# A change to a kernel

A Trainium2 kernel in raw Bass. Each change is traced through the code before it is run; then its result is given, and at the end why.

## The inputs

The reference program's inputs, by name, type and shape:

~~~text
x: float32 [8, 256, 256]
ctx_512: float32 [8, 64, 64]
L0_attn_weight: float32 [2, 256]
L0_attn_bias: float32 [256]
L0_attn_decay_value: float32 [2, 1]
L0_xattn_Wq: float32 [256, 256]
L0_xattn_Wkv_expand: float32 [512, 64]
L0_xattn_Wout: float32 [256, 256]
L0_ffn_router_w: float32 [256, 8]
L0_ffn_gate_w: float32 [8, 256, 256]
L0_ffn_up_w: float32 [8, 256, 256]
L0_ffn_down_w: float32 [8, 256, 256]
L0_ffn_shared_gate_w: float32 [256, 256]
L0_ffn_shared_up_w: float32 [256, 256]
L0_ffn_shared_down_w: float32 [256, 256]
L1_attn_W_q: float32 [256, 256]
L1_attn_W_kv: float32 [256, 256]
L1_attn_W_o: float32 [256, 256]
L1_xattn_Wq: float32 [2048, 256]
L1_xattn_w_kc_q: float32 [16, 128, 192]
L1_xattn_w_kc_kv: float32 [16, 128, 64]
L1_xattn_W_qr: float32 [16, 192, 64]
L1_xattn_W_kr: float32 [16, 64, 64]
L1_xattn_Wo: float32 [256, 2048]
L1_ffn_w_gate_up: float32 [2048, 256]
L1_ffn_w_proj: float32 [256, 1024]
~~~

## The kernel

This version passes the check below. Parts that the changes do not touch are left out, as marked.

~~~python
import concourse.bass as bass
from concourse import mybir
from contextlib import ExitStack
import numpy as np
F32, F16, BF16, I32 = mybir.dt.float32, mybir.dt.float16, mybir.dt.bfloat16, mybir.dt.int32
ALU = mybir.AluOpType
ACT = mybir.ActivationFunctionType
AX = mybir.AxisListType
P = 128
NB, S, D = 8, 256, 256
T = S // P
C = D // P
L, DC = 64, 64
# ... lines 14 to 16 left out
NE = 8
KQ, DCQ, R = 128, 192, 64
FH = 1024
# ... lines 20 to 23 left out
LANES = 4
ELANES = 7
NT = (NTOK + NE * (P - 1)) // P
HEADS = 2
NPREP = 8
FW = 768
VW = 2 * HD + 2
# ... lines 31 to 34 left out
ROWS = P // PAIR
# ... lines 36 to 87 left out
TURNS = [(kind, n) for n in range(NPREP) for kind in "hef"]
# ... lines 89 to 93 left out
    def wait_ge(self, sem, value):
        if self.passed.get(sem.num, 0) < value:
            self.q.wait_ge(sem, value)
            self.passed[sem.num] = value
# ... lines 98 to 101 left out
class Plan:
    SHARED = {"made_pe": ("pm_mm", "pt", "pd", "po", "pb"), "made_act": ("pm_hi", "pt_hi", "ps_hi", "pd_hi", "po_c", "pb_hi"),
              "made_dve": ("pm_dv", "pm_diag", "pm_w", "pm_lo", "pt_lo", "ps_lo", "pd_lo", "pb_lo"),
              "fold_pe": ("hk", "ha", "hw", "hb", "hc"), "fold_act": ("hk_c", "ha_c", "hw_c", "hb_c", "hq_hi", "ho_hi"),
              "fold_dve": ("hq_lo", "ho_lo"), "ternary_dve": ("f_sc", "f_gt"), "table_dve": ("tb_cnt", "tb_tile", "tb_tok"),
              "expert_pe": ("x_t", "x_gu", "x_b", "x_dn"), "expert_act": ("x_t_hi", "x_tan", "x_b_hi", "x_out"),
              "expert_dve": ("x_t_lo", "x_h", "x_b_lo")}
# ... lines 109 to 119 stand in the diff
        for k, (e, _, after, _, _, _) in self.parts.items():
            left[k] = len(after)
            for a in after:
                assert a in self.parts, (k, a)
                then.setdefault(a, []).append(k)
        for k, n in left.items():
            if n == 0:
                waiting[self.parts[k][0]][k] = 0
        bank_end, holder = [0] * n_banks, [None] * n_banks
        starts = {}
        while any(waiting.values()):
            best = None
# ... lines 132 to 145 stand in the diff
                    best = found
            assert best, "no part can start"
            _, k, at = best
            e, length, _, _, banks, until = self.parts[k]
            del waiting[e][k]
# ... lines 151 to 163 left out
            for t in then.get(k, ()):
                left[t] -= 1
                if left[t] == 0:
                    waiting[self.parts[t][0]][t] = max(ends[a] for a in self.parts[t][2])
# ... lines 168 to 174 left out
        self.starts, self.ends = starts, ends
        return max(ends.values())
def lay_plan():
    p = Plan()
    every = range(NB)
    def chain(name, u, g, after, rank, pe=48, hi=60, lo=68, lo_on="DVE"):
# ... lines 181 to 208 left out
    for n in range(3):
        p.add("ps_hi", 0, n, "ACT", (21, 105, 62)[n], [("in_shared", 0, 0)], 0.2)
        p.add("ps_lo", 0, n, "DVE", (17, 122, 70)[n], [("ps_hi", 0, n)], 0.2)
    for n in range(2):
        chain("pd", 0, n, [("in_spec", 0, 0)], 0.3, pe=175)
# ... lines 214 to 220 stand in the diff
    for n, (kind, i) in enumerate(turns):
        rank = 0.5 + 0.25 * n
        freed = [(last_of[turns[n - 2][0]], 0, turns[n - 2][1])] if n > 1 else []
        if kind == "e":
# ... lines 225 to 227 left out
            p.add("eg_lo", 0, i, "DVE", 122, [("eg_hi", 0, i)], rank)
            p.add("ed_hi", 0, i, "ACT", 63, [("in_e", 0, i)] + early, rank)
            p.add("ed_lo", 0, i, "DVE", 76, [("ed_hi", 0, i), ("eg_lo", 0, i)], rank)
        elif kind == "h":
            p.add("ld_h", 0, i, "SP", 360, freed, rank)
            p.add("in_h", 0, i, "AIR", 350, [("ld_h", 0, i)])
            before = [("ho_lo", 0, i - 1)] if i else []
            p.add("hk", 0, i, "PE", 25, [("in_h", 0, i)] + before, rank, 1, ("hk_c", 0, i))
            p.add("hk_c", 0, i, "ACT", 30, [("hk", 0, i)], rank)
            p.add("ha", 0, i, "PE", 190, [("in_h", 0, i)] + before, rank, 2, ("ha_c", 0, i))
            p.add("ha_c", 0, i, "ACT", 115, [("ha", 0, i)], rank)
            p.add("hw", 0, i, "PE", 55, [("in_h", 0, i)] + before, rank, 1, ("hw_c", 0, i))
            p.add("hw_c", 0, i, "ACT", 60, [("hw", 0, i)], rank)
            p.add("hb", 0, i, "PE", 180, [("ha_c", 0, i)], rank, 1, ("hb_c", 0, i))
            p.add("hb_c", 0, i, "ACT", 60, [("hb", 0, i)], rank)
            p.add("hc", 0, i, "PE", 155, [("hb_c", 0, i), ("hw_c", 0, i), ("hk_c", 0, i)], rank, 1, ("ho_lo", 0, i))
            p.add("hq_hi", 0, i, "ACT", 38, [("hc", 0, i)], rank)
            p.add("hq_lo", 0, i, "DVE", 42, [("hq_hi", 0, i)], rank)
            p.add("ho_hi", 0, i, "ACT", 38, [("hq_lo", 0, i)], rank)
            p.add("ho_lo", 0, i, "DVE", 42, [("ho_hi", 0, i)], rank)
        else:
            p.add("ld_f", 0, i, "SP", 140, freed, rank)
            p.add("in_f", 0, i, "AIR", 350, [("ld_f", 0, i)])
            p.add("f_16", 0, i, "ACT", 82, [("in_f", 0, i)], rank)
            p.add("f_sc", 0, i, "DVE", 160, [("f_16", 0, i)], rank)
            p.add("f_gt", 0, i, "DVE", 183, [("f_sc", 0, i)], rank)
            for n2 in range(4):
                p.add("f_q", 0, 4 * i + n2, "POOL", 164, [("f_q", 0, 4 * i + n2 - 1) if n2 else ("f_gt", 0, i)], rank)
            p.add("fw", 0, i, "PE", 40, [("f_q", 0, 4 * i + 3)], rank, 1, ("fw_c", 0, i))
            p.add("fw_c", 0, i, "ACT", 88, [("fw", 0, i)], rank)
    prepared = [(last_of[k], 0, i) for k, i in turns[-2:]]
    for u in every:
        o = u - LANES if u >= LANES else None
        k = u + 0.0
        def old(name, g=0):
            return (name, o, g) if o is not None else None
# ... lines 264 to 279 left out
        p.add("res", u, 0, "DVE", 69, [("proj", u, 0), ("xb", u, 0)], k)
        norm(u, 0, k)
        chain("turn", u, 1, [("ln_x", u, 0)], k)
        chain("q", u, 0, [("turn_lo", u, 1), ("pt_lo", 0, 0), old("proj", 2)], k, pe=136)
        p.add("max", u, 0, "PE", 100, [("q_lo", u, 0), ("kv_bd", u, 0)], k, 4, [("max_v", u, g) for g in range(4)])
        for g in range(4):
            p.add("max_v", u, g, "DVE", 69, [("max", u, 0)], k)
        p.add("mt", u, 0, "PE", 34, [("max_v", u, 3)], k, 1, ("mt_c", u, 0))
        p.add("mt_c", u, 0, "ACT", 36, [("mt", u, 0)], k)
        p.add("sc", u, 0, "PE", 310, [("mt_c", u, 0), ("kv_vlo", u, 0)], k, 4, [("ex_f", u, g) for g in range(4)])
        for g in range(4):
            two = ("pv", u, g - 2) if g > 1 else None
            p.add("ex_h", u, g, "ACT", 60, [("sc", u, 0), two], k)
            p.add("ex_f", u, g, "ACT", 60, [("ex_h", u, g), ("ex_l", u, g - 1) if g else old("in_sent")], k)
            p.add("ex_l", u, g, "POOL", 118, [("ex_f", u, g), two], k)
            if g % 2 == 0:
                p.add("pv", u, g, "PE", 44, [("ex_l", u, g)], k, 1, ("of", u, g // 2))
            else:
                p.add("pv", u, g, "PE", 44, [("ex_l", u, g), ("pv", u, g - 1)], k)
                p.add("of", u, g // 2, "DVE", 70, [("pv", u, g)], k)
        chain("ot", u, 0, [("of", u, 0), ("of", u, 1)], k)
        p.add("proj", u, 1, "PE", 136, [("ot_lo", u, 0), ("pt_lo", 0, 1)], k, 1, ("res", u, 1))
        p.add("res", u, 1, "DVE", 69, [("proj", u, 1)], k)
        norm(u, 1, k)
        chain("turn", u, 2, [("ln_x", u, 1)], k)
        p.add("rt", u, 0, "PE", 40, [("turn_lo", u, 2), ("ps_lo", 0, 0)], k - 0.5, 1, ("rt_top", u, 0))
# ... lines 306 to 309 left out
        before = [("rk_seen", u - 1, 0)] if u else []
# ... lines 311 to 323 left out
        p.add("res", u, 2, "DVE", 69, [("proj", u, 2)], late)
        p.add("st_mid", u, 0, "SP", 45, [("res", u, 2)], late)
        p.add("in_mid", u, 0, "AIR", 250, [("st_mid", u, 0)])
    p.add("ld_tab", 0, 0, "SP", 140, [("pv", LANES, 3)], 6)
    p.add("in_tab", 0, 0, "AIR", 250, [("ld_tab", 0, 0)])
    p.add("tb", 0, 0, "PE", 10, [("rk_seen", NB - 1, 0)], 6, 1, ("tb_cnt", 0, 0))
    p.add("tb_cnt", 0, 0, "DVE", 120, [("tb", 0, 0)], 6)
    p.add("tb_tile", 0, 0, "DVE", 600, [("tb_cnt", 0, 0), ("in_tab", 0, 0)], 6)
    p.add("tb_tok", 0, 0, "DVE", 450, [("tb_tile", 0, 0), ("rk_slot", NB - 1, 0)], 22)
    for n in range(NT):
        k = 10 + 0.1 * n
        o = n - ELANES if n >= ELANES else None
        gate = [("tb_tile", 0, 0), ("in_zero", 0, 0)] + [("in_sent", u, 0) for u in every]
        if n < LANES:
            gate += prepared
        p.add("x_ld", n, 0, "SP", 160, gate + ([("x_in_st", o, 0)] if o is not None else []), k)
        p.add("x_in", n, 0, "AIR", 250, [("x_ld", n, 0)])
        chain("x_t", n, 0, [("x_in", n, 0)], k, pe=28, hi=38, lo=42)
        p.add("x_gu", n, 0, "PE", 137, [("x_t_lo", n, 0), ("ed_lo", 0, NE - 1)], k, 1, ("x_h", n, 0))
        p.add("x_tan", n, 0, "ACT", 38, [("x_gu", n, 0)], k)
        p.add("x_h", n, 0, "DVE", 88, [("x_tan", n, 0)], k)
        chain("x_b", n, 0, [("x_h", n, 0)], k, pe=28, hi=38, lo=42)
        p.add("x_dn", n, 0, "PE", 72, [("x_b_lo", n, 0)], k, 1, ("x_out", n, 0))
        p.add("x_out", n, 0, "ACT", 38, [("x_dn", n, 0)], k)
        p.add("x_st", n, 0, "SP", 45, [("x_out", n, 0)], k)
        p.add("x_in_st", n, 0, "AIR", 250, [("x_st", n, 0)])
    for u in range(NB, 2 * NB):
# ... lines 351 to 364 left out
        p.add("kd_lo", u, 0, "POOL", 43, [("kd_hi", u, 0)], k)
        chain("kt", u, 0, [("rope", u, 0), old("sc", 3)], k, pe=20, hi=29, lo=28)
        p.add("res", u, 0, "DVE", 70, [("in_gt", u, 0), ("in", u, 0)], k)
        norm(u, 0, k)
        chain("turn", u, 0, [("ln_x", u, 0)], k)
        for t in range(T):
            p.add("ft", u, t, "PE", 136, [("turn_lo", u, 0), ("pd_lo", 0, 1)], k, 1, ("ft_raw", u, t))
            p.add("ft_sq", u, t, "ACT", 60, [("ft", u, t)], k)
            p.add("ft_raw", u, t, "ACT", 60, [("ft_sq", u, t)], k)
            p.add("ft_n", u, t, "DVE", 62, [("ft_sq", u, t)], k)
        p.add("nr", u, 0, "POOL", 120, [("ft_n", u, 1)], k)
        p.add("nr_k", u, 0, "DVE", 69, [("nr", u, 0), ("ft_raw", u, 1)], k)
        p.add("nr_q", u, 0, "POOL", 128, [("nr", u, 0), ("ft_raw", u, 1)], k + 0.1)
        p.add("nk_hi", u, 0, "ACT", 63, [("nr_k", u, 0)], k)
        p.add("nk_lo", u, 0, "POOL", 117, [("nk_hi", u, 0)], k)
        p.add("cs", u, 0, "PE", 72, [("nk_lo", u, 0)], k, 1, ("cs_x", u, 0))
        p.add("cs_x", u, 0, "DVE", 135, [("cs", u, 0), ("nr_q", u, 0)], k)
        p.add("cs_v", u, 0, "POOL", 148, [("cs_x", u, 0)], k)
        chain("vt", u, 0, [("cs_v", u, 0)], k)
# ... lines 384 to 403 left out
        p.add("proj", u, 2, "PE", 525, [("ot_lo", u, g) for g in range(4)], k, 1, ("res", u, 2))
        p.add("res", u, 2, "DVE", 69, [("proj", u, 2)], k)
        norm(u, 2, k)
        chain("turn", u, 2, [("ln_x", u, 2)], k)
        for g in range(4):
            one = [("hf", u, g - 1)] if g else []
            p.add("gu", u, g, "PE", 180, [("turn_lo", u, 2)] + prepared, k, 2, ("hf", u, g))
            p.add("gu_t", u, g, "ACT", 60, [("gu", u, g)] + one, k)
            p.add("hf", u, g, "DVE", 140, [("gu_t", u, g)] + ([("hf_lo", u, g - 1), ("sq", u, g - 1)] if g else []), k)
            p.add("hf_hi", u, g, "ACT", 63, [("hf", u, g)], k)
            p.add("hf_lo", u, g, "POOL", 120, [("hf_hi", u, g)], k)
            p.add("sq", u, g, "ACT", 63, [("hf", u, g), ("ss", u, g - 1) if g > 1 else None], k)
            if g:
                p.add("ss", u, g, "POOL", 131, [("sq", u, g), ("sq", u, 0)], k)
        p.add("proj", u, 3, "PE", 425, [("hf_lo", u, g) for g in range(4)], k, 1, ("res", u, 3))
        p.add("rm", u, 0, "PE", 80, [("ss", u, 3)], k, 1, ("rm_v", u, 0))
        p.add("rm_v", u, 0, "DVE", 20, [("rm", u, 0)], k)
        p.add("rm_pow", u, 0, "POOL", 75, [("rm_v", u, 0)], k)
# ... lines 422 to 428 stand in the diff
    with ctx:
        program(nc, A, K, out, ctx)
def program(nc, A, K, out, ctx):
# ... lines 432 to 439 left out
    def done(name, u, g=0):
        return says(name), plan.place[(name, u, g)]
    def sb(name, shape, dt=F32):
        return ctx.enter_context(nc.sbuf_tensor(name, shape, dt))
# ... lines 444 to 460 left out
        def back(self, at=0):
# ... lines 462 to 464 left out
    k.nc, k.A, k.K, k.out, k.plan, k.says, k.done = nc, A, K, out, plan, says, done
# ... lines 466 to 472 left out
    k.n_const = sum(name not in late + k.first for name in K)
# ... lines 474 to 503 left out
    for n in range(2):
        W = Box()
        at = wide.at
# ... lines 507 to 563 left out
        B.top, B.first, B.score = (small[:, (NE + m) * T:(NE + m + 1) * T] for m in range(3))
# ... lines 565 to 567 left out
        B.of = B.y
        B.hf = B.y.rearrange("p t n -> p (t n)")
# ... lines 570 to 585 left out
    tab.cnt, tab.nt, tab.ones8, tab.ends = (a.tile([NE]) for n in range(4))
    tab.cnt_i = a.tile([NE], I32)
    tab.begin, tab.last_at, tab.late_by = (a.tile([NE]) for n in range(3))
# ... lines 589 to 613 left out
        def part(at, words, dt=F32):
# ... lines 615 to 641 left out
        B.of = part(3584, 512).rearrange("p (n t e) -> p n t e", n=2, t=T)
        B.hf, B.s1, B.sg = part(2048, 512), part(2560, 512), part(3072, 512)
# ... lines 644 to 654 left out
    k.dma = {n: sem("d_" + n) for n in ("mix", "cross", "const", "shared", "spec", "zero", "tab")}
    for n, many in (("x", LANES), ("ctx", LANES), ("mid", LANES), ("sent", LANES), ("got", LANES), ("row", ELANES), ("made", ELANES), ("stage", 2), ("lane_out", LANES)):
        k.dma[n] = [sem(f"d_{n}{i}") for i in range(many)]
# ... lines 658 to 673 left out
def sync_program(k, sp):
    nc, A, K, kc, dma, done = k.nc, k.A, k.K, k.kc, k.dma, k.done
# ... lines 676 to 711 left out
    def ld_tab(u, g):
        sp.wait_ge(*done("pv", LANES, 3))
        for name in ("tile_no", "expert_no", "region_edges"):
            load(kc[name], K[name][0], dma["tab"])
    def stage_free(kind, i):
        n = k.stage_no[kind, i] - 2
        if n >= 0:
            before, at = TURNS[n]
            sp.wait_ge(*done({"e": "ed_lo", "h": "ho_lo", "f": "fw_c"}[before], 0, at))
# ... lines 721 to 775 left out
    def x_ld(n, g):
        X = k.X[n % ELANES]
        sp.wait_ge(*done("tb_tile", 0))
# ... lines 779 to 781 left out
        if n < LANES:
            for i in (NPREP - 2, NPREP - 1):
                sp.wait_ge(*done("fw_c", 0, i))
                sp.wait_ge(*done("ho_lo", 0, i))
            sp.wait_ge(*done("ed_lo", 0, NE - 1))
# ... lines 787 to 796 left out
    parts = {f.__name__: f for f in (ld_mix, ld_cross, ld_const, ld_shared, ld_spec, ld_zero, ld_tab, ld_e, ld_h, ld_f, ld, ld_ctx, st_mid, x_ld,
# ... lines 798 to 809 left out
def tensor_program(k, pe):
    nc, kc, dma, done, says, lane = k.nc, k.kc, k.dma, k.done, k.says, k.lane
    pre, mm = k.pre, nc.tensor.matmul
    def bank(name, u, g=0, n=0):
        before = k.plan.room[(name, u, g)][n]
        if before:
            pe.wait_ge(*done(*before))
# ... lines 817 to 840 left out
    def pt(u, n):
        pe.wait_ge(dma["mix"], 16 * 9)
# ... lines 843 to 856 left out
    def po(u, g):
        pe.wait_ge(dma["mix"], 16 * 9)
# ... lines 859 to 861 left out
    def pb(u, g):
        pe.wait_ge(*done("po_c", 0))
        b = bank("pb", 0)
        for c in range(C):
            for j in range(C):
                last = mm(b[:, c * D:(c + 1) * D], pre.dftb[:, j, c * P:(c + 1) * P], pre.wot[:, j, :], start=(j == 0), stop=(j == C - 1))
        last.then_inc(says("pb"), 1)
    def hk(u, j):
        pe.wait_ge(*lands(k, "h", j))
        if j:
            pe.wait_ge(*done("ho_lo", 0, j - 1))
        W = k.W[k.stage_no["h", j] % 2]
        flip(bank("hk", 0, j), [(n * DC, R, W.kr[:, n, :]) for n in range(HEADS)]).then_inc(says("hk"), 1)
    def ha(u, j):
        pe.wait_ge(*lands(k, "h", j))
        W = k.W[k.stage_no["h", j] % 2]
        for n in range(HEADS):
            b = bank("ha", 0, j, n)
            for q in range(2):
                last = mm(b[0:96, q * D:(q + 1) * D], W.cq[:, n, q * 96:(q + 1) * 96], W.wq[:, n, :], start=True, stop=True)
        last.then_inc(says("ha"), 1)
    def hw(u, j):
        pe.wait_ge(*lands(k, "h", j))
        W = k.W[k.stage_no["h", j] % 2]
        flip(bank("hw", 0, j), [(n * D + o * P, P, W.wo[:, o, n * KQ:(n + 1) * KQ]) for n in range(HEADS) for o in range(C)]).then_inc(says("hw"), 1)
    def hb(u, j):
        pe.wait_ge(*done("ha_c", 0, j))
        W, b = k.W[k.stage_no["h", j] % 2], bank("hb", 0, j)
# ... lines 890 to 893 left out
    def hc(u, j):
# ... lines 895 to 900 left out
                   start=True, stop=True)
        for n in range(HEADS):
            last = mm(b[n * DC:(n + 1) * DC, D:2 * D], W.ckv[:, n, :], k.t3[:, n * D:(n + 1) * D], start=True, stop=True)
        last.then_inc(says("hc"), 1)
    def fw(u, i):
        pe.wait_ge(*done("f_q", 0, 4 * i + 3))
        W, b = k.W[k.stage_no["f", i] % 2], bank("fw", 0, i)
        view = b[:, :].bitcast(BF16)
        blocks = [(c * 2 * P + j * P, P, W.qa[:, j * D + c * P:j * D + (c + 1) * P]) for c in range(C) for j in range(2)]
        blocks += [(512 + o * P, P, W.qa[:, 512 + o * P:512 + (o + 1) * P]) for o in range(C)]
        flip(view, blocks, BF16).then_inc(says("fw"), 1)
    def turn(u, n):
        B = lane(u)
        if u < NB and n == 0:
            pe.wait_ge(dma["mix"], 16 * 9)
# ... lines 916 to 919 left out
    def ctx(u, g):
        pe.wait_ge(dma["mix"], 16 * 9)
        pe.wait_ge(dma["ctx"][u % LANES], 32 * visit(u))
        flip(bank("ctx", u), [(0, DC, lane(u).ctx)]).then_inc(says("ctx"), 1)
    def kv(u, g):
        B = lane(u)
        pe.wait_ge(*done("ctx_lo", u))
        pe.wait_ge(*done("pt_lo", 0, 2))
# ... lines 928 to 931 left out
    def proj(u, n):
        B = lane(u)
        if u < NB:
            if n == 0:
                pe.wait_ge(*done("turn_lo", u, 0))
                pe.wait_ge(*done("pm_lo", 0))
                last = project(bank("proj", u, n), B.xT, k.w_mix, C)
            elif n == 1:
                pe.wait_ge(*done("ot_lo", u))
                pe.wait_ge(*done("pt_lo", 0, 1))
                last = project(bank("proj", u, n), B.oT, k.w_o0, C)
            else:
                pe.wait_ge(*done("hs_lo", u))
                pe.wait_ge(*done("ps_lo", 0, 2))
                last = project(bank("proj", u, n), B.oT, k.w_sd, C)
        elif n == 1:
            pe.wait_ge(*done("vt_lo", u))
            pe.wait_ge(*done("pb_lo", 0))
            last = project(bank("proj", u, n), B.vT, k.w_o1, C)
        elif n == 2:
            b = bank("proj", u, n)
            for t in range(T):
                for q in range(NP):
                    pe.wait_ge(*done("ot_lo", u, q // 2))
                    at = (q % 2) * S + t * P
# ... lines 957 to 966 left out
    def q(u, g):
        B = lane(u)
        b = None
        if u < NB:
            pe.wait_ge(*done("turn_lo", u, 1))
            pe.wait_ge(*done("pt_lo", 0, 0))
# ... lines 973 to 976 left out
        else:
            pe.wait_ge(*done("turn_lo", u, 1))
            pe.wait_ge(*done("ho_lo", 0, NPREP - 1))
# ... lines 980 to 985 left out
    def max(u, g):
        B = lane(u)
        if u < NB:
            pe.wait_ge(*done("q_lo", u))
            pe.wait_ge(*done("kv_bd", u))
            pe.wait_ge(dma["const"], 16 * k.n_const)
            banks = [bank("max", u, 0, n) for n in range(ROWS)]
            for t in range(T):
                for m in range(C):
                    for n, b in enumerate(banks):
                        rows = slice(n * PAIR, (n + 1) * PAIR)
                        mm(b[:, (t * C + m) * P:(t * C + m + 1) * P], B.qT[0][rows, m, t * P:(t + 1) * P],
                           B.kp[0][rows, m, :, :].rearrange("p j k -> p (j k)"), start=(t == 0 and m == 0), stop=False)
            for b in banks:
                last = mm(b[:, 0:D], kc["identity_bf"], kc["causal_rows"], start=False, stop=True)
        else:
            t, half = g // 2, g % 2
            pe.wait_ge(*done("kt_lo", u))
            b = bank("max", u, g)
            for n in range(4):
                h = 4 * half + n
                pe.wait_ge(*done("q_lo", u, h // 2))
                at = (h % 2) * S + t * P
                last = mm(b[:, n * P:(n + 1) * P], B.qT[0][:, h // 2, at:at + P], B.kvT[0], start=True, stop=True)
        last.then_inc(says("max"), 1)
    def mt(u, g):
        for n in range(4):
            pe.wait_ge(*done("max_v", u, n))
        flip(bank("mt", u), [(t * P, NH, lane(u).mx[:, t, :]) for t in range(T)]).then_inc(says("mt"), 1)
    def sc(u, g):
        B = lane(u)
        pe.wait_ge(*done("mt_c", u))
        if u < NB:
            banks = [bank("sc", u, 0, n) for n in range(ROWS)]
# ... lines 1020 to 1037 left out
    def pv(u, g):
# ... lines 1039 to 1041 left out
        if u < NB:
            pe.wait_ge(*done("kv_vlo", u))
            b = bank("pv", u, g) if g % 2 == 0 else k.bank("pv", u, g - 1)
            for n in range(2):
                h = 2 * g + n
                for t in range(T):
                    at = (t * 4 + h % 4) * VW
# ... lines 1049 to 1052 left out
        else:
            pe.wait_ge(*done("kd_lo", u))
            for n in range(2):
                b = bank("pv", u, g, n)
                for t in range(T):
                    at = t * (P + 2)
# ... lines 1059 to 1062 left out
        last.then_inc(says("pv"), 1)
    def ot(u, g):
        B = lane(u)
        if u < NB:
            for n in range(2):
                pe.wait_ge(*done("of", u, n))
            last = flip(bank("ot", u), [(c * S + s * P, P, B.of[:, c, s * P:(s + 1) * P]) for c in range(C) for s in range(T)])
        else:
            pe.wait_ge(*done("of", u, g))
            last = flip(bank("ot", u, g), [(n * S + t * P, P, B.of[:, n, t, :]) for n in range(2) for t in range(T)])
        last.then_inc(says("ot"), 1)
    def rt(u, g):
        B = lane(u)
        pe.wait_ge(*done("turn_lo", u, 2))
        pe.wait_ge(*done("ps_lo", 0, 0))
# ... lines 1078 to 1097 left out
    def sh(u, m):
        B = lane(u)
        pe.wait_ge(*done("turn_lo", u, 2))
        pe.wait_ge(*done("ps_lo", 0, 1))
# ... lines 1102 to 1106 left out
    def tb(u, g):
        pe.wait_ge(*done("rk_seen", NB - 1))
        mm(bank("tb", 0)[:, 0:NE], kc["all_ones"], k.seen[NB], start=True, stop=True).then_inc(says("tb"), 1)
# ... lines 1110 to 1113 left out
    def expert(n):
        if n not in k.expert_of:
            pe.wait_ge(*done("tb_tile", 0))
            k.expert_of[n] = nc.tensor.value_load(k.tile_exp[0:1, n:n + 1], min_val=0, max_val=NE - 1)
        return k.expert_of[n]
    def x_gu(n, g):
        X = k.X[n % ELANES]
        pe.wait_ge(*done("x_t_lo", n))
        pe.wait_ge(*done("ed_lo", 0, NE - 1))
        e = expert(n)
        b = bank("x_gu", n)
        gu = tuple(w[:, bass.ds(e, 1), :].rearrange("p a n -> p (a n)") for w in k.w_egu)
        for c in range(C):
            last = mm3(b[:, :], cut(X.xT, ALL, slice(c * P, (c + 1) * P)), tuple(w[:, c * 2 * D:(c + 1) * 2 * D] for w in gu), c == 0, c == C - 1)
        last.then_inc(says("x_gu"), 1)
    def x_b(n, g):
        X = k.X[n % ELANES]
        pe.wait_ge(*done("x_h", n))
# ... lines 1132 to 1138 left out
        for c in range(C):
            last = mm3(b[:, 0:D], cut(X.hT, ALL, slice(c * P, (c + 1) * P)), tuple(w[:, c * D:(c + 1) * D] for w in dn), c == 0, c == C - 1)
        last.then_inc(says("x_dn"), 1)
    def ft(u, t):
        B = lane(u)
        pe.wait_ge(*done("turn_lo", u, 0))
        pe.wait_ge(*done("pd_lo", 0, 1))
        b = bank("ft", u, t)
        for c in range(C):
            last = mm3(b[:, :], cut(B.xT, ALL, c, slice(t * P, (t + 1) * P)), cut(k.w_dft, ALL, c, ALL), c == 0, c == C - 1)
        last.then_inc(says("ft"), 1)
    def kt(u, g):
        pe.wait_ge(*done("rope", u))
# ... lines 1152 to 1163 left out
    def vt(u, g):
        pe.wait_ge(*done("cs_v", u))
        flip(bank("vt", u), square(lane(u).qc)).then_inc(says("vt"), 1)
    def gu(u, g):
        B = lane(u)
        pe.wait_ge(*done("turn_lo", u, 2))
        for i in (NPREP - 2, NPREP - 1):
            pe.wait_ge(*done("fw_c", 0, i))
        for half in range(2):
            b = bank("gu", u, g, half)
            for n in range(2):
                for c in range(C):
                    at = half * FH + (2 * g + n) * P
# ... lines 1177 to 1179 left out
            last.then_inc(says("gu"), 1)
# ... lines 1181 to 1189 left out
    parts = {f.__name__: f for f in (pm_mm, pt, pd, po, pb, hk, ha, hw, hb, hc, fw, turn, ctx, kv, proj, q, max, mt, sc, pv, ot, rt, rk, sh, tb,
# ... lines 1191 to 1193 left out
def scalar_program(k, act):
    nc, kc, dma, done, says, lane, bank = k.nc, k.kc, k.dma, k.done, k.says, k.lane, k.bank
# ... lines 1196 to 1224 left out
    def first_made():
        act.wait_ge(*done("pm_lo", 0))
        act.wait_ge(*done("pb_lo", 0))
        for n in range(3):
            act.wait_ge(*done("pt_lo", 0, n))
            act.wait_ge(*done("ps_lo", 0, n))
        for n in range(2):
            act.wait_ge(*done("pd_lo", 0, n))
# ... lines 1233 to 1242 left out
    def hk_c(u, j):
        act.wait_ge(*done("hk", 0, j))
        fn(k.krT, bank("hk", 0, j)[0:R, 0:HEADS * DC], ACT.Copy).then_inc(says("hk_c"), 1)
    def ha_c(u, j):
        act.wait_ge(*done("ha", 0, j))
        for n in range(HEADS):
            last = fn(k.t1[:, n, :, :], bank("ha", 0, j, n)[0:96, :].rearrange("p (q n) -> p q n", q=2), ACT.Copy)
        last.then_inc(says("ha_c"), 1)
    def hw_c(u, j):
        act.wait_ge(*done("hw", 0, j))
        fn(k.t3, bank("hw", 0, j)[:, :], ACT.Copy).then_inc(says("hw_c"), 1)
# ... lines 1254 to 1256 left out
    def hq_hi(u, j):
        act.wait_ge(*done("hc", 0, j))
        at = j * HEADS * DC
        fn(k.w_lq[0][:, :, at:at + HEADS * DC], bank("hc", 0, j)[:, 0:D].rearrange(cn, c=C), ACT.Copy).then_inc(says("hq_hi"), 1)
# ... lines 1261 to 1267 left out
    def fw_c(u, i):
        act.wait_ge(*done("fw", 0, i))
        v = bank("fw", 0, i)[:, :].bitcast(BF16)
        fn(k.w_fgu[:, :, i * 2 * P:(i + 1) * 2 * P], v[:, 0:512].rearrange(cn, c=C), ACT.Copy)
        fn(k.w_fp[:, i, :], v[:, 512:768], ACT.Copy).then_inc(says("fw_c"), 1)
# ... lines 1273 to 1290 left out
    def ctx_hi(u, g):
        act.wait_ge(*done("ctx", u))
        if u >= LANES:
            act.wait_ge(*done("pv", u - LANES, 3))
# ... lines 1295 to 1300 left out
    def kv_vhi(u, g):
        B = lane(u)
        act.wait_ge(*done("kv_klo", u))
        act.wait_ge(dma["const"], 16 * k.n_const)
# ... lines 1305 to 1317 left out
    def mt_c(u, g):
        act.wait_ge(*done("mt", u))
        fn(lane(u).mT[0:NH, :], bank("mt", u)[0:NH, 0:S], ACT.Copy).then_inc(says("mt_c"), 1)
    def scores(u, g):
        return bank("sc", u, g) if u >= NB else bank("sc", u, 0, g)
    def ex_h(u, g):
        act.wait_ge(*done("sc", u, g if u >= NB else 0))
        if g > 1:
            act.wait_ge(*done("pv", u, g - 2))
# ... lines 1327 to 1341 left out
    def rt_gate(u, g):
        B = lane(u)
        act.wait_ge(*done("rt_top", u))
        fn(B.score, B.top, ACT.Tanh, scale=0.5).then_inc(says("rt_gate"), 1)
# ... lines 1346 to 1350 left out
    def hs_hi(u, g):
        B = lane(u)
        act.wait_ge(*done("sh_h", u, 1))
        fn(B.oT[0], B.hf.rearrange(cn, c=C), ACT.Copy).then_inc(says("hs_hi"), 1)
# ... lines 1355 to 1357 left out
    def x_tan(n, g):
        act.wait_ge(*done("x_gu", n))
        fn(k.X[n % ELANES].tmp, bank("x_gu", n)[:, 0:D], ACT.Tanh, scale=0.5).then_inc(says("x_tan"), 1)
# ... lines 1361 to 1366 left out
    def kd_hi(u, g):
        B = lane(u)
        act.wait_ge(*done("rope", u))
        if u >= NB + LANES:
            act.wait_ge(*done("pv", u - LANES, 3))
# ... lines 1372 to 1377 left out
    def ft_sq(u, t):
        act.wait_ge(*done("ft", u, t))
        fn(lane(u).sq[:, t, :], bank("ft", u, t)[:, :], ACT.Square).then_inc(says("ft_sq"), 1)
    def ft_raw(u, t):
        act.wait_ge(*done("ft", u, t))
        fn(lane(u).qk[:, :, t, :], bank("ft", u, t)[:, :].rearrange("p (a n) -> p a n", a=2), ACT.Copy).then_inc(says("ft_raw"), 1)
    def nk_hi(u, g):
        B = lane(u)
        act.wait_ge(*done("nr_k", u))
# ... lines 1387 to 1390 left out
    def gu_t(u, g):
        act.wait_ge(says("gu"), 2 * k.plan.place[("gu", u, g)] - 1)
        if g:
            act.wait_ge(*done("hf", u, g - 1))
        fn(lane(u).sg, bank("gu", u, g, 0)[:, :], ACT.Tanh, scale=0.5).then_inc(says("gu_t"), 1)
    def hf_hi(u, g):
        B = lane(u)
        act.wait_ge(*done("hf", u, g))
        fn(B.hT[0][:, 2 * g:2 * g + 2, :].rearrange("p m n -> p (m n)"), B.hf, ACT.Copy).then_inc(says("hf_hi"), 1)
    def sq(u, g):
        B = lane(u)
        act.wait_ge(*done("hf", u, g))
# ... lines 1403 to 1406 left out
        fn(B.s1 if g else B.ss, B.hf, ACT.Square).then_inc(says("sq"), 1)
    parts = {f.__name__: f for f in (pm_hi, pt_hi, ps_hi, pd_hi, po_c, pb_hi, eg_hi, ed_hi, hk_c, ha_c, hw_c, hb_c, hq_hi, ho_hi, f_16, fw_c, ln_x, turn_hi,
# ... lines 1409 to 1412 left out
def vector_program(k, dve):
    nc, kc, dma, done, says, lane, bank = k.nc, k.kc, k.dma, k.done, k.says, k.lane, k.bank
# ... lines 1415 to 1418 left out
    def pm_dv(u, g):
        dve.wait_ge(dma["mix"], 16 * 9)
# ... lines 1421 to 1438 left out
    def pm_lo(u, g):
        dve.wait_ge(*done("pm_hi", 0))
        rest(k.w_mix[1], pre.pw[0], k.w_mix[0]).then_inc(says("pm_lo"), 1)
    def pt_lo(u, n):
# ... lines 1443 to 1454 left out
        last.then_inc(says("pt_lo"), 1)
    def ps_lo(u, n):
        dve.wait_ge(*done("ps_hi", 0, n))
        w = (k.w_router, k.w_sgu, k.w_sd)[n]
        rest(w[1], pre.raw_s[n], w[0]).then_inc(says("ps_lo"), 1)
    def pd_lo(u, n):
        dve.wait_ge(*done("pd_hi", 0, n))
        hi, lo = cut(k.w_dft, ALL, ALL, slice(n * D, (n + 1) * D))
        rest(lo, bank("pd", 0, n)[:, :].rearrange(cn, c=C), hi).then_inc(says("pd_lo"), 1)
    def pb_lo(u, g):
        dve.wait_ge(*done("pb_hi", 0))
        rest(k.w_o1[1], bank("pb", 0)[:, :].rearrange(cn, c=C), k.w_o1[0]).then_inc(says("pb_lo"), 1)
# ... lines 1467 to 1469 left out
    def ed_lo(u, e):
        dve.wait_ge(*done("ed_hi", 0, e))
        rest(k.w_ed[1][:, e, :], k.W[k.stage_no["e", e] % 2].ed.rearrange("p c n -> p (c n)"), k.w_ed[0][:, e, :]).then_inc(says("ed_lo"), 1)
# ... lines 1473 to 1484 left out
        dve.step(V.tensor_reduce(W.sc32, groups(W.w16), AX.X, ALU.add, apply_absolute_value=True))
# ... lines 1486 to 1505 left out
    def turn_lo(u, n):
        B = lane(u)
        dve.wait_ge(*done("turn_hi", u, n))
        rest(B.xT[1], bank("turn", u, n)[:, :].rearrange(cn, c=C), B.xT[0]).then_inc(says("turn_lo"), 1)
# ... lines 1510 to 1517 left out
    def kv_vlo(u, g):
        B = lane(u)
        dve.wait_ge(*done("kv_vhi", u))
        dve.wait_ge(dma["const"], 16 * k.n_const)
# ... lines 1522 to 1558 left out
    def max_v(u, g):
# ... lines 1560 to 1565 left out
        V.tensor_reduce(o, b, AX.X, ALU.max).then_inc(says("max_v"), 1)
    def of(u, g):
        B = lane(u)
        if u < NB:
            dve.wait_ge(*done("pv", u, 2 * g + 1))
            if g:
                dve.wait_ge(*done("of", u, g - 1))
# ... lines 1573 to 1577 left out
        else:
            dve.wait_ge(*done("pv", u, g))
# ... lines 1580 to 1588 left out
        last.then_inc(says("of"), 1)
# ... lines 1590 to 1602 left out
    def rt_hot(u, g):
# ... lines 1604 to 1607 left out
        dve.wait_ge(dma["const"], 16 * k.n_const)
# ... lines 1609 to 1612 left out
    def rt_xs(u, g):
# ... lines 1614 to 1616 left out
        V.tensor_tensor(B.xs, B.x, B.score.unsqueeze(2).broadcast_to([P, T, D]), ALU.mult).then_inc(says("rt_xs"), 1)
# ... lines 1618 to 1626 left out
    def rk_slot(u, g):
# ... lines 1628 to 1635 left out
        V.tensor_copy(B.slot, B.first).then_inc(says("rk_slot"), 1)
# ... lines 1637 to 1640 left out
    def sh_h(u, m):
        B = lane(u)
        dve.wait_ge(*done("sh_t", u, m))
        swiglu(bank("sh", u, m), B.sg, B.hf[:, m * S:(m + 1) * S]).then_inc(says("sh_h"), 1)
    def tb_cnt(u, g):
        dve.wait_ge(*done("tb", 0))
        dve.wait_ge(*done("pv", LANES, 3))
        dve.step(V.tensor_copy(tab.cnt, bank("tb", 0)[:, 0:NE]))
# ... lines 1649 to 1652 left out
        V.tensor_tensor_scan(tab.ends, tab.ones8, tab.nt, 0.0, ALU.mult, ALU.add).then_inc(says("tb_cnt"), 1)
    def tb_tile(u, g):
        dve.wait_ge(*done("tb_cnt", 0))
# ... lines 1656 to 1676 left out
        V.tensor_copy(k.tile_exp, ex[0:1, :]).then_inc(says("tb_tile"), 1)
    def tb_tok(u, g):
        for v in range(NB):
            dve.wait_ge(*done("rk_slot", v))
        dve.wait_ge(*done("tb_tile", 0))
        begin, last_at, late_by, base = tab.begin, tab.last_at, tab.late_by, kc["region_base"][:, 0, :]
# ... lines 1683 to 1697 left out
        V.tensor_tensor(k.made_at, k.slot_of, tab.r_base, ALU.add).then_inc(says("tb_tok"), 1)
    def x_t_lo(n, g):
        X = k.X[n % ELANES]
        dve.wait_ge(*done("x_t_hi", n))
        rest(X.xT[1], bank("x_t", n)[:, 0:D], X.xT[0]).then_inc(says("x_t_lo"), 1)
    def x_h(n, g):
        X = k.X[n % ELANES]
        dve.wait_ge(*done("x_tan", n))
        swiglu(bank("x_gu", n), X.tmp, X.h).then_inc(says("x_h"), 1)
# ... lines 1707 to 1714 left out
    def ft_n(u, t):
        B = lane(u)
        dve.wait_ge(*done("ft_sq", u, t))
        V.tensor_reduce(B.n2[:, t, :].rearrange("p (a h) -> p a h", a=2), B.sq[:, t, :].rearrange("p (a h k) -> p a h k", a=2, h=NH),
                        AX.X, ALU.add).then_inc(says("ft_n"), 1)
    def nr_k(u, g):
        B = lane(u)
        dve.wait_ge(*done("nr", u))
        for t in range(T):
            dve.wait_ge(*done("ft_raw", u, t))
        v = B.kn.rearrange("p t (h k) -> p t h k", h=NH)
        V.tensor_tensor(v, v, B.rs[:, :, NH:2 * NH].unsqueeze(3).broadcast_to([P, T, NH, 16]), ALU.mult).then_inc(says("nr_k"), 1)
    def cs_x(u, g):
        B, b = lane(u), bank("cs", u)
        dve.wait_ge(*done("cs", u))
        dve.wait_ge(*done("nr_q", u))
# ... lines 1731 to 1740 left out
    def hf(u, g):
        B = lane(u)
        dve.wait_ge(*done("gu_t", u, g))
        dve.step(V.scalar_tensor_tensor(B.sg, B.sg, 1.0, bank("gu", u, g, 0)[:, :], ALU.add, ALU.mult))
        dve.wait_ge(says("gu"), 2 * k.plan.place[("gu", u, g)])
# ... lines 1746 to 1748 left out
        V.tensor_tensor(B.hf, B.sg, bank("gu", u, g, 1)[:, :], ALU.mult).then_inc(says("hf"), 1)
# ... lines 1750 to 1753 left out
    parts = {f.__name__: f for f in (pm_dv, pm_diag, pm_w, pm_lo, pt_lo, ps_lo, pd_lo, pb_lo, eg_lo, ed_lo, hq_lo, ho_lo, f_sc, f_gt, ln, turn_lo,
# ... lines 1755 to 1758 left out
def pool_program(k, pool):
    nc, kc, dma, done, says, lane = k.nc, k.kc, k.dma, k.done, k.says, k.lane
    pre, G = k.pre, nc.gpsimd
    def pm_pow(u, g):
# ... lines 1763 to 1765 left out
        pool.wait_ge(dma["mix"], 16 * 9)
# ... lines 1767 to 1777 left out
    def kv_bd(u, g):
        B = lane(u)
        pool.wait_ge(*done("kv_klo", u))
        pool.wait_ge(dma["const"], 16 * k.n_const)
# ... lines 1782 to 1788 left out
    def xb(u, g):
        B = lane(u)
        pool.wait_ge(dma["mix"], 16 * 9)
# ... lines 1792 to 1795 left out
    def ex_l(u, g):
# ... lines 1797 to 1799 left out
        if g > 1:
            pool.wait_ge(*done("pv", u, g - 2))
        G.tensor_tensor(B.pl[r], B.pf, B.ph[r], ALU.subtract).then_inc(says("ex_l"), 1)
    def rk_send(u, g):
        B = lane(u)
        pool.wait_ge(*done("rk_slot", u))
# ... lines 1806 to 1814 left out
    def gt(u, g):
        B, i = lane(u), u - NB
        opened()
        pool.wait_ge(*done("tb_tok", 0))
# ... lines 1819 to 1823 left out
    def f_q(u, n):
        i, step = n // 4, n % 4
        W, ng = k.W[k.stage_no["f", i] % 2], FW // GRP
        if step:
            pool.wait_ge(*done("f_q", 0, n - 1))
# ... lines 1829 to 1839 left out
        last.then_inc(says("f_q"), 1)
# ... lines 1841 to 1861 left out
    def nr(u, g):
        B = lane(u)
        for t in range(T):
            pool.wait_ge(*done("ft_n", u, t))
        G.tensor_tensor(B.rs, B.n2, k.minus_half[:, 0:1].unsqueeze(2).broadcast_to([P, T, 2 * NH]), ALU.pow).then_inc(says("nr"), 1)
    def nr_q(u, g):
# ... lines 1868 to 1872 left out
        G.tensor_tensor(v, v, B.rs[:, :, 0:NH].unsqueeze(3).broadcast_to([P, T, NH, 16]), ALU.mult).then_inc(says("nr_q"), 1)
# ... lines 1874 to 1905 left out
    parts = {f.__name__: f for f in (pm_pow, ln_pow, kv_bd, xb, ex_l, rk_send, gt, f_q, rope, kd_lo, nr, nr_q, nk_lo, cs_v, hs_lo, hf_lo, ss, rm_pow)}
# ... lines 1907 to 1935 left out
~~~

## The check

Each version is built for the chip and then run in the instruction-level simulator with its race detector on. The run must end, and the outputs must be finite and agree with the reference within bounds. A version can fail by a data race, a semaphore race, a deadlock, NaN or inf, wrong values, a read of memory that it has not written, or a refusal by the build. The simulator fills memory that was never written with NaN and refuses most reads of bytes that still belong to an earlier tile.

## Change 1, to the kernel above

~~~diff
--- before.py
+++ after.py
@@ -109,11 +109,47 @@
     COUNTS = {part: sem for sem, parts in SHARED.items() for part in parts}
     EDGE = {"PE": 20, "ACT": 8, "DVE": 8, "POOL": 10, "SP": 0, "AIR": 0}
     def __init__(self):
-        self.parts, self.order, self.place = {}, {e: [] for e in self.EDGE}, {}
-        self.banks, self.room, self.held = {}, {}, {}
+        self.parts = {}
     def add(self, name, u, g, engine, length, after=(), rank=0.0, banks=0, until=None):
         self.parts[(name, u, g)] = (engine, length, [k for k in after if k], rank, banks, until)
-    def lay(self, n_banks):
+    def settle(self, n_banks, passes):
+        then = {k: [] for k in self.parts}
+        for k, (_, _, after, _, _, _) in self.parts.items():
+            for a in after:
+                then[a].append(k)
+        urgency, best = {k: v[3] for k, v in self.parts.items()}, None
+        for n in range(passes):
+            end = self.lay(n_banks, urgency)
+            if best is None or end < best[0]:
+                best = (end, urgency)
+            urgency = self.as_late(then)
+        return self.lay(n_banks, best[1])
+    def as_late(self, then):
+        left = {k: len(v) for k, v in then.items()}
+        free, begin = {e: 0 for e in self.EDGE}, {}
+        ready = {e: {} for e in self.EDGE}
+        for k, n in left.items():
+            if n == 0:
+                ready[self.parts[k][0]][k] = 0
+        while any(ready.values()):
+            best = None
+            for e, some in ready.items():
+                for k, t in some.items():
+                    at = t + self.EDGE[e] if e == "AIR" else max(t + self.EDGE[e], free[e])
+                    score = (at, -self.ends[k])
+                    if best is None or score < best[0]:
+                        best = (score, k, at)
+            _, k, at = best
+            e, length, after = self.parts[k][:3]
+            del ready[e][k]
+            free[e] = begin[k] = at + length
+            for a in after:
+                left[a] -= 1
+                if left[a] == 0:
+                    ready[self.parts[a][0]][a] = max(begin[t] for t in then[a])
+        return {k: -t for k, t in begin.items()}
+    def lay(self, n_banks, urgency):
+        self.order, self.place, self.banks, self.room, self.held = {e: [] for e in self.EDGE}, {}, {}, {}, {}
         ends, free = {}, {e: 0 for e in self.EDGE}
         waiting = {e: {} for e in self.EDGE}
         left, then = {}, {}
@@ -132,14 +168,14 @@
             for e, ready in waiting.items():
                 found = None
                 for k, t in ready.items():
-                    _, length, _, rank, banks, _ = self.parts[k]
+                    banks = self.parts[k][4]
                     if banks:
                         open_ = sorted(b for b in bank_end if b is not None)
                         if len(open_) < banks:
                             continue
                         t = max(t, open_[banks - 1])
                     at = t if e == "AIR" else max(t, free[e])
-                    score = (at, rank)
+                    score = (at, urgency[k])
                     if found is None or score < found[0]:
                         found = (score, k, at)
                 if found and (best is None or found[0] < best[0]):
@@ -214,7 +250,7 @@
     p.add("po", 0, 0, "PE", 45, [("in_spec", 0, 0), ("in_mix", 0, 0)], 0.3, 1, ("po_c", 0, 0))
     p.add("po_c", 0, 0, "ACT", 60, [("po", 0, 0)], 0.3)
     chain("pb", 0, 0, [("po_c", 0, 0)], 0.3, pe=175)
-    early = [("pm_lo", 0, 0), ("pd_lo", 0, 1), ("pb_lo", 0, 0), ("ps_lo", 0, 2), ("ps_lo", 0, 1), ("ps_lo", 0, 0), ("pt_lo", 0, 2), ("pt_lo", 0, 1),
+    early = [("pm_lo", 0, 0), ("pd_lo", 0, 0), ("pd_lo", 0, 1), ("pb_lo", 0, 0), ("ps_lo", 0, 2), ("ps_lo", 0, 1), ("ps_lo", 0, 0), ("pt_lo", 0, 2), ("pt_lo", 0, 1),
              ("pt_lo", 0, 0)]
     turns = TURNS
     last_of = {"e": "ed_lo", "h": "ho_lo", "f": "fw_c"}
@@ -422,7 +458,7 @@
         p.add("res", u, 3, "DVE", 110, [("rm_pow", u, 0), ("proj", u, 3)], k)
         norm(u, 3, k)
         p.add("st", u, 0, "SP", 45, [("ln_x", u, 3)], k)
-    p.lay(8)
+    p.settle(8, 6)
     return p
 def build(nc, A, K, out):
     ctx = ExitStack()
~~~

### Trace

1. The hunks in order.
- `__init__` keeps only `parts`; `order`, `place`, `banks`, `room`, `held` are made afresh in `lay`.
- `settle` lays the plan six times and re-lays the shortest one.
- `as_late` makes a backward schedule and returns `-begin` per part as urgency.
- `lay` breaks ties of `at` by `urgency[k]` instead of `rank`.
- `early` gains `("pd_lo", 0, 0)`.
- `lay_plan` calls `p.settle(8, 6)`. No tile, shape or operand changes. All five queue orders, the semaphore places and the bank assignment may change.

2. Does repeated laying leave stale state? `lay` resets its five tables on entry, and `ends, free`, `waiting` and `left, then` are local. `self.ends` is set before `as_late` reads it. The final `lay(n_banks, best[1])` recreates the best plan, since the loop is deterministic. The state is clean.

3. Does `then[a].append(k)` fail on an unknown part? The first thing `settle` does is index every `a`; `lay` already asserts the same membership. No new KeyError arises.

4. What does the order have to obey? `lay` guarantees the `after` lists and, for PSUM banks, that the holder's `until` part is laid before the next taker. The engine programs wait by `done(...)`, which uses the new `place`. Counts of one semaphore follow the order of their own engine, so values stay consistent. Any other wait in the code that has no path in `after`, however, was satisfied only by the old tie-breaking: equal `rank`, strict `score < found[0]`, so the part that became ready first or stood first in the dict won. Each such wait now has to be tested.

5. `first_made` waits for `pd_lo` 0 and 1. The old `early` had only `pd_lo` 1. The new entry closes exactly this gap.

6. `gu` waits `fw_c` 6 and 7; `x_ld` also `ho_lo` 6, 7 and `ed_lo` 7. `turns[-2:]` is e7 and f7. `freed` links turn 23 (f7) to turn 21 (h7) and turn 22 (e7) to turn 20 (f6), so `ho_lo` 7 and `fw_c` 6 are ancestors; `ho_lo` 6 comes through `before`. These waits are covered in any order.

7. `ha` and `hw` have no code wait on `ho_lo` j-1, while `hk` has one. If `ha(j)` moves ahead of `hk(j)`, can `ha_c(j)` overwrite `k.t1` while `hb(j-1)` reads it? The plan gives `ha(j)` the edge `before`, so ACT carries `hq_hi(j-1)` ahead of `ha_c(j)`, and `hq_hi` waits for `hc(j-1)`. That count also comes after `hb(j-1)`; the Trainium skill on the tensor engine says matmuls complete in program order. `k.t3` and `k.krT` are protected by the same wait.

8. `tb_tok` waits `rk_slot` for all v, the plan names only `NB - 1`. Could `rk_slot` 6 come after `tb_tok` on DVE? The `x_ld` gate contains every `in_sent`, which makes the earlier slots urgent, and `tb_tile` takes 600 before `tb_tok`. The rank parts' entries are left out, but an inversion looks unlikely.

9. `mt` waits `max_v` 0 to 3, while the plan has `mt` after `max_v` 3 only. In the printed edges `max_v` 0, 1, 2 have no successor; `until` does not enter `then`. In the old order all four had rank k and ready time equal, so 0, 1, 2, 3 was the order. Now `as_late` makes 0 to 2 ready at backward time 0, and gives them a small `begin`, so an urgency near 0, while `max_v` 3 inherits the long tail. `max_v` 3 is picked first. A deadlock needs `max_v` 0 to fall behind a DVE part that depends on `mt` or on a PE part queued behind `mt`, so DVE would have to stay busy until such a part is ready. Possible, not certain.

10. `nr` is tighter. Plan: `p.add("nr", u, 0, "POOL", 120, [("ft_n", u, 1)], k)`. Code: `for t in range(T): pool.wait_ge(*done("ft_n", u, t))`. Likewise `nr_k` waits `ft_raw` 0 and 1, while the plan names only 1. Does anything printed follow `ft_n(u,0)` or `ft_raw(u,0)`? Nothing does.

11. The backward pass on these: `ft_n(u,0)` and `ft_raw(u,0)` for u = 8 to 15 are sinks, ready at 0. The real tail runs through `st`, then `ln_x`, `res` at DVE, so DVE and ACT are free at the start of the backward schedule and take these sinks at once, in descending `ends`. `begin` becomes some hundreds; `ft_sq(u,0)` and `ft(u,0)` follow closely. `ft(8,1)` on the other hand carries nr, nr_k, nk_hi, cs, the attention, proj and the feed-forward. So `urgency` of `ft(8,0)` is far above (later than) that of `ft(8,1)`, and even later than most PE work of every lane.

12. Forward pass: `turn_lo(u,0)` ends and both `ft` become ready together. `ft(u,1)` wins. `ft(u,0)` then starts only when PE has no more urgent part ready at that moment. From the start of `ft(u,1)` to `nr_k(u)` on DVE pass 136 + 60 + 62 + 120 = 378 plus edges. PE has other lanes' blocks: proj 525 and 425, gu 180 each. One proj 2 can fill the window. `ft(u,0)` needs 136 + 60 more before `ft_n(u,0)` stands in DVE's order.

13. The outcome where it is late: DVE order is `nr_k(u)`, ..., `ft_n(u,0)`. DVE halts at `nr_k`, waiting for `nr`; POOL halts at `nr`, waiting for `ft_n(u,0)`, which stands behind `nr_k` on DVE. That is a cycle. ACT offers a second one: `ft_raw(u,0)` behind `nk_hi(u)`, which waits `nr_k`, which waits `ft_raw(u,0)`.

14. Could `settle` escape by keeping pass 0, the rank order? Only if none of five refined passes is shorter. Leaving out two real dependencies makes the refined lengths look shorter, so a refined pass is likely to be kept.

15. The exact order cannot be formed, as lines 151 to 163, lines 168 to 174 and several plan entries are left out. The missing edges themselves are printed. First in rank is the `ft_n(u,0)` / `nr` / `nr_k` cycle; the `max_v` inversion comes next; races come last. The `early` edge repairs one of this kind only. The forecast is a deadlock, with real doubt whether idle slots on PE let `ft(u,0)` slip in each time.

Verdict before the run: it deadlocks (chance of passing: 37 in 100).

### Result

The version failed with a data race.

~~~text
RaceCondition: Single-core race (core 0)
READ(c_identity) without proper synchronization with prior op WRITE(c_identity) that updates d_mix to 48, but this READ only waited on d_mix >= 0. The prior op is SDMA packets on HWDGE queue of SP (qSPDynamicHW) engines 0,1,2,3,4,5,6,7,8,9,10,11,12,13,14,15 (#10 on engine 0).
Prior Instruction I-59 :  SP DMACopy out=[dt.float32@c_identity_set:[[128, 128], [1, 128]]] in=[dt.float32@const_identity_set:[[128, 128], [1, 128]]] queue=qSPDynamicHW mode=Copy oob_is_err=True cce_op=AluOpType.bypass single_packet=False ant_dge_precooked=True  update:S[d_mix]+=16
Current Instruction I-725 :  PE Matmult out=[dt.float32@bank2_set:[[512, 64], [1, 64]]] in=[dt.float32@c_identity_set:[[128, 64], [1, 64]], dt.float32@wide_set+15760:[[20320, 64], [1, 64]]] start_tensor_calc=True stop_tensor_calc=True is_transpose=True tile_size=(64, 64) tile_position=(0, 0) 
~~~

## Trying a fix

The identity load I-59 raises `d_mix` to 48. The PE transpose I-725 reads `c_identity` having waited on `d_mix` only for 0. Its 64 by 64 input in `wide_set` and 64-column output fit the first `flip` of `hk`: `R` and `DC` are 64. `hk` waits for `lands(k, "h", j)`, and its plan edges name only `in_h` and `ho_lo`. Under rank, some earlier PE part likely waited for `16 * 9` first; `score = (at, urgency[k])` can put `hk` ahead. The repair needs that wait and an `in_mix` edge, so that SP cannot stall before the load. `hw` flips likewise; `fw` likely reads `identity_bf`, for which `max` waits on const. Other order-dependent waits are printed for `mt`, `of`, `nr`, `nr_k` and `tb_tok`, likely also `nr_q`; their plan edges are completed, and `max`, whose plan line is left out, gets its edges too in case they are missing.

~~~diff
--- before.py
+++ after.py
@@ -269,9 +269,9 @@
             p.add("in_h", 0, i, "AIR", 350, [("ld_h", 0, i)])
             before = [("ho_lo", 0, i - 1)] if i else []
-            p.add("hk", 0, i, "PE", 25, [("in_h", 0, i)] + before, rank, 1, ("hk_c", 0, i))
+            p.add("hk", 0, i, "PE", 25, [("in_h", 0, i), ("in_mix", 0, 0)] + before, rank, 1, ("hk_c", 0, i))
             p.add("hk_c", 0, i, "ACT", 30, [("hk", 0, i)], rank)
             p.add("ha", 0, i, "PE", 190, [("in_h", 0, i)] + before, rank, 2, ("ha_c", 0, i))
             p.add("ha_c", 0, i, "ACT", 115, [("ha", 0, i)], rank)
-            p.add("hw", 0, i, "PE", 55, [("in_h", 0, i)] + before, rank, 1, ("hw_c", 0, i))
+            p.add("hw", 0, i, "PE", 55, [("in_h", 0, i), ("in_mix", 0, 0)] + before, rank, 1, ("hw_c", 0, i))
             p.add("hw_c", 0, i, "ACT", 60, [("hw", 0, i)], rank)
             p.add("hb", 0, i, "PE", 180, [("ha_c", 0, i)], rank, 1, ("hb_c", 0, i))
@@ -333,5 +333,5 @@
             else:
                 p.add("pv", u, g, "PE", 44, [("ex_l", u, g), ("pv", u, g - 1)], k)
-                p.add("of", u, g // 2, "DVE", 70, [("pv", u, g)], k)
+                p.add("of", u, g // 2, "DVE", 70, [("pv", u, g), ("of", u, 0) if g > 1 else None], k)
         chain("ot", u, 0, [("of", u, 0), ("of", u, 1)], k)
         p.add("proj", u, 1, "PE", 136, [("ot_lo", u, 0), ("pt_lo", 0, 1)], k, 1, ("res", u, 1))
@@ -366,5 +366,5 @@
     p.add("tb_cnt", 0, 0, "DVE", 120, [("tb", 0, 0)], 6)
     p.add("tb_tile", 0, 0, "DVE", 600, [("tb_cnt", 0, 0), ("in_tab", 0, 0)], 6)
-    p.add("tb_tok", 0, 0, "DVE", 450, [("tb_tile", 0, 0), ("rk_slot", NB - 1, 0)], 22)
+    p.add("tb_tok", 0, 0, "DVE", 450, [("tb_tile", 0, 0)] + [("rk_slot", v, 0) for v in every], 22)
     for n in range(NT):
         k = 10 + 0.1 * n
@@ -409,7 +409,7 @@
             p.add("ft_raw", u, t, "ACT", 60, [("ft_sq", u, t)], k)
             p.add("ft_n", u, t, "DVE", 62, [("ft_sq", u, t)], k)
-        p.add("nr", u, 0, "POOL", 120, [("ft_n", u, 1)], k)
-        p.add("nr_k", u, 0, "DVE", 69, [("nr", u, 0), ("ft_raw", u, 1)], k)
-        p.add("nr_q", u, 0, "POOL", 128, [("nr", u, 0), ("ft_raw", u, 1)], k + 0.1)
+        p.add("nr", u, 0, "POOL", 120, [("ft_n", u, t) for t in range(T)], k)
+        p.add("nr_k", u, 0, "DVE", 69, [("nr", u, 0)] + [("ft_raw", u, t) for t in range(T)], k)
+        p.add("nr_q", u, 0, "POOL", 128, [("nr", u, 0)] + [("ft_raw", u, t) for t in range(T)], k + 0.1)
         p.add("nk_hi", u, 0, "ACT", 63, [("nr_k", u, 0)], k)
         p.add("nk_lo", u, 0, "POOL", 117, [("nk_hi", u, 0)], k)
@@ -459,4 +459,9 @@
         norm(u, 3, k)
         p.add("st", u, 0, "SP", 45, [("ln_x", u, 3)], k)
+    for u in range(2 * NB):
+        p.parts[("mt", u, 0)][2].extend(("max_v", u, g) for g in range(4))
+        if u >= NB:
+            for g in range(4):
+                p.parts[("max", u, g)][2].extend(("q_lo", u, 2 * (g % 2) + n) for n in range(2))
     p.settle(8, 6)
     return p
@@ -904,4 +909,5 @@
         last.then_inc(says("pb"), 1)
     def hk(u, j):
+        pe.wait_ge(dma["mix"], 16 * 9)
         pe.wait_ge(*lands(k, "h", j))
         if j:
@@ -918,4 +924,5 @@
         last.then_inc(says("ha"), 1)
     def hw(u, j):
+        pe.wait_ge(dma["mix"], 16 * 9)
         pe.wait_ge(*lands(k, "h", j))
         W = k.W[k.stage_no["h", j] % 2]
@@ -940,4 +947,5 @@
         last.then_inc(says("hc"), 1)
     def fw(u, i):
+        pe.wait_ge(dma["const"], 16 * k.n_const)
         pe.wait_ge(*done("f_q", 0, 4 * i + 3))
         W, b = k.W[k.stage_no["f", i] % 2], bank("fw", 0, i)
~~~

PE now waits for all nine mix loads before the first flip in `hk` or `hw`, whichever comes first, and the plan keeps that wait satisfiable. The added edges follow waits in the engine programs, or a likely one in `nr_q`, and remove the inversions named in steps 9 to 13. The const wait in `fw` has no plan edge and relies on `ld_const` coming early on SP. Dependencies in left-out lines may still be missing, so a second fault is quite possible. Chance of passing: 52 in 100.

The patched version passed the check.

The run confirms that the patched version passes; it was not run on a chip. The patch cures the race. `hk` and `hw` give up starting before all nine mix loads have landed. Neither wait can be counted on to stand in for the other, since no printed edge puts `hk` and `hw` of one head group in order. No run tested the other hunks alone: the const wait in `fw`, the edges for `max` and `nr_q`, and which PE part waited earlier under rank are guesses at left-out lines. The body of `flip` is left out too, so that `hw` reads `c_identity` is taken from the shared helper.

## Why change 1 failed

A plan edge only orders parts when the queues are laid and issues no wait; on the chip, a semaphore wait orders a read after a DMA's write, and a wait passed earlier on the same queue covers later instructions there. Before the change an earlier PE part, likely one such as `po`, supplied it; in the changed order none did ahead of I-725. The Trainium skill on DMA says only the full semaphore count means data has landed; a chip could therefore transpose through an unlanded identity.

The trace in hindsight. Step 4 went wrong by narrowing the search: "Each such wait now has to be tested." It considered waits lacking a plan edge, but not reads lacking a wait. Its account of the old order as ties of "equal `rank`" was also too narrow: `po` and `hk` have unequal ranks, and `at` is compared before rank. Step 7 then visited `hk`, `ha` and `hw` and tested only buffer reuse. The contrast was printed: `ctx` waits for `dma["mix"]` before `flip`, `hk` does not.

Step 5 is right for `first_made`. The trace did not ask the same of `ft`: it waits only for `pd_lo` 1 while reading `cut(k.w_dft, ALL, c, ALL)`, so with the halves reordered its own wait does not cover `pd_lo` 0. It then depends on an indirect path, which the printed lines do not settle.

Steps 9 to 13 found edges that the printed plan really lacks, for `mt`, `nr` and `nr_k`. The patched version adds them, but no run shows whether the failing plan would also have deadlocked there. Step 14's "likely to be kept" rested on no computed plan, though the changed PE order fits it. Its reason was also untested: the missing edges are missing from the rank pass as well, and no lengths were compared. Step 15 forecast a deadlock where the check reported a data race, and it dismissed races as secondary without listing what each moved PE part reads.

To carry over. When a change reorders a queue, list for each part that can move every operand it reads or overwrites, shared constants included, and require an order against the other access that holds in every plan the edges allow. That order may come from its own wait, from a chain of waits through the parts whose counts it waits for, or from a wait made by a part that a plan edge keeps earlier on its queue. Waits absent from the plan are only the other half of the check.
